# Transformer stages ending in paged attention and a routed expert layer

A Trainium2 kernel in raw Bass, and a series of changes to it. Each change is traced through the code, then its result is given.

The kernel runs token mixing with normalization, an attention stage, two gated feed-forward stages, a second attention stage, a linear memory stage, paged attention and a routed expert stage, one after another on the tensor, scalar and vector queues. Sync loads inputs and weights, GpSimd gathers cache rows, the tensor engine multiplies and transposes into the eight banks of `ps`, and the scalar and vector engines copy and transform the results into `work`, `wmid` and `prep`. In the paged stage the tensor loop walks 32 blocks in groups of four: `scores` fills banks 2 and 3, `turn` transposes the probabilities of the first 128 keys, `turn_last` transposes the last 32 keys of each of the group's four blocks into bank 6, and `values` sums into bank 7. The scalar engine exponentiates, copies bank 6 into `plastT` and bank 7 into `oT`, while the vector engine scales and normalizes. All ordering between engines comes from named semaphores that count completed instructions.

## The inputs

The reference program's inputs, by name, type and shape:

~~~text
x: float32 [32, 32, 256]
itok_B_1_198: int32 [32]
itok_B_0_7: int32 [32]
cond_1: float32 [32, 1]
itok_Bx257_0_4111: int32 [32, 257]
itok_B_37_3939: int32 [32]
L0_cond_weights: float32 [200, 32, 32]
L0_attn_ln_g: float32 [256]
L0_attn_ln_b: float32 [256]
L0_attn_Wq: float32 [256, 256]
L0_attn_bq: float32 [256]
L0_attn_Wk: float32 [256, 256]
L0_attn_bk: float32 [256]
L0_attn_Wv: float32 [256, 256]
L0_attn_bv: float32 [256]
L0_attn_Wo: float32 [256, 256]
L0_attn_bo: float32 [256]
L0_cond2_Wg: float32 [256, 1024]
L0_cond2_Wu: float32 [256, 1024]
L0_cond2_Wd: float32 [1024, 256]
L0_cond2_Ag: float32 [8, 256, 16]
L0_cond2_Bg: float32 [8, 16, 1024]
L0_cond2_Au: float32 [8, 256, 16]
L0_cond2_Bu: float32 [8, 16, 1024]
L0_cond2_Ad: float32 [8, 1024, 16]
L0_cond2_Bd: float32 [8, 16, 256]
L0_ffn_w_gate: float32 [1024, 256]
L0_ffn_w_up: float32 [1024, 256]
L0_ffn_w_down: float32 [256, 1024]
L1_cond_Wq: float32 [256, 256]
L1_cond_Wk: float32 [256, 256]
L1_cond_Wv: float32 [256, 256]
L1_cond_Wo: float32 [256, 256]
L1_attn_Wq: float32 [256, 256]
L1_attn_Wk: float32 [256, 256]
L1_attn_Wv: float32 [256, 256]
L1_attn_Wo: float32 [256, 256]
L1_attn_bank_weights: float32 [16, 4]
L1_attn_memories: float32 [4, 16, 16, 16]
L1_attn_memory_norms: float32 [4, 16, 16]
L1_cond2_Wq: float32 [256, 256]
L1_cond2_Wk: float32 [128, 256]
L1_cond2_Wv: float32 [128, 256]
L1_cond2_Wo: float32 [256, 256]
L1_cond2_q_norm_scale: float32 [32]
L1_cond2_k_norm_scale: float32 [32]
L1_cond2_k_blocks: float32 [4112, 4, 16, 32]
L1_cond2_v_blocks: float32 [4112, 4, 16, 32]
L1_ffn_Wr: float32 [16, 256]
L1_ffn_bias: float32 [16]
L1_ffn_Wg: float32 [16, 256, 128]
L1_ffn_Wu: float32 [16, 256, 128]
L1_ffn_Wd: float32 [16, 128, 256]
L1_ffn_sWg: float32 [256, 128]
L1_ffn_sWu: float32 [256, 128]
L1_ffn_sWd: float32 [128, 256]
~~~

## The kernel

This version passes the check below. Parts that the changes do not touch are left out, as marked.

~~~python
from contextlib import ExitStack
import numpy as np
import concourse.bass as bass
from concourse import mybir
F32 = mybir.dt.float32
I32 = mybir.dt.int32
U32 = mybir.dt.uint32
ALU = mybir.AluOpType
ACT = mybir.ActivationFunctionType
AXX = mybir.AxisListType.X
P = 128
B, S, D = 32, 32, 256
T = B * S
KC = D // P
NT = T // P
HALF = T // 2
NH, HD = 16, 16
HID = 1024
NAD, RANK = 8, 16
NBANK = 4
NE = 16
GRP, PHD = 4, 32
BLK, WIN, NSLOT = 16, 128, 257
NKEY = WIN + S
NU = (NKEY + BLK - 1) // BLK + 1
KVROWS = 16 * NSLOT * BLK
NGT = B + B * S // P
NWR = 3
NEG = -1.0e30
BIG = float(2 ** 17)
STEP = float(2 ** 100)
PI = float(np.pi)
def constants():
# ... lines 34 to 37 left out
    c["causal"] = np.tile(m, (1, NH))
# ... lines 39 to 67 left out
def chunks(w):
    k = w.shape[0] // P
    return w.reshape(k, P, -1).transpose(1, 0, 2).reshape(P, -1)
def rows(v):
    return np.broadcast_to(v.reshape(1, -1), (P, v.size))
def layout(i):
# ... lines 74 to 88 left out
    z[:64] = np.tile(bw, (NBANK, 1))
# ... lines 90 to 128 left out
    f["wL"] = np.concatenate([chunks(i["L1_attn_Wq"].T), chunks(i["L1_attn_Wo"].T),
                              bdm.reshape(P, -1), nrc.reshape(P, -1)], axis=1)
    wq = i["L1_cond2_Wq"].reshape(GRP, 2, PHD, D).transpose(1, 0, 2, 3).reshape(D, D)
    wo = i["L1_cond2_Wo"].reshape(D, GRP, 2, PHD).transpose(0, 2, 1, 3).reshape(D, D)
    proj = np.concatenate([wq, i["L1_cond2_Wk"], i["L1_cond2_Wv"]], axis=0).T
    f["wP"] = np.concatenate([chunks(proj), chunks(wo.T)], axis=1)
    kv = [i["L1_cond2_" + n].transpose(0, 2, 1, 3).reshape(KVROWS, GRP * PHD) for n in ("k_blocks", "v_blocks")]
    f["cache"] = np.concatenate(kv, axis=1)
    gate = np.concatenate([i["L1_ffn_Wg"].transpose(1, 0, 2).reshape(D, -1), i["L1_ffn_sWg"]], axis=1)
    up = np.concatenate([i["L1_ffn_Wu"].transpose(1, 0, 2).reshape(D, -1), i["L1_ffn_sWu"]], axis=1)
    down = np.concatenate([i["L1_ffn_Wd"].reshape(-1, D), i["L1_ffn_sWd"]], axis=0)
    f["wR"] = chunks(i["L1_ffn_Wr"].T)
    f["wE"] = np.concatenate([chunks(gate), chunks(up), chunks(down)], axis=1)
    return f, at
def program(nc, small_at, x_tok_d, x_feat_d, mix_table, small_d, ints_d, wA_d, wB_d, wF_d, wG_d, wL_d, wP_d,
            cache, wR_d, wE_d, out):
    new_kv = nc.dram_tensor("new_kv", [T, 2 * P], F32).ap()
    route_d = nc.dram_tensor("route", [NE, T], F32).ap()
    with ExitStack() as ctx:
        sems = {}
        def sem(name):
            if name not in sems:
                sems[name] = ctx.enter_context(nc.semaphore(name))
            return sems[name]
        def sb(name, cols, dt=F32):
            return ctx.enter_context(nc.sbuf_tensor(name, [P, cols], dt))
        small = sb("small", small_d.shape[1])
        ints = sb("ints", ints_d.shape[1], I32)
        xT = sb("xT", KC * T)[:, :].rearrange("p (c t) -> p c t", c=KC)
        wbig = sb("wbig", wF_d.shape[1] + wG_d.shape[1])
        wmid = sb("wmid", wA_d.shape[1] + wB_d.shape[1] + wL_d.shape[1])
        wpage = wbig[:, wE_d.shape[1]:wE_d.shape[1] + wP_d.shape[1]]
        wrt = sb("wrt", wR_d.shape[1])
        work = sb("work", 21504)
        prep = sb("prep", 2048)
        prepi = sb("prepi", 640, I32)
        ps = ctx.enter_context(nc.psum_tensor("ps", [P, 8, 512], F32))
        def const(name):
            a, b = small_at[name]
            return small[:, a:b]
        def cut(t, at, n):
            return t[:, at:at + n]
        ident = const("ident")
        xnT = cut(work, 0, 2048).rearrange("p (c t) -> p c t", c=KC)
        attT = xnT
        yT = cut(work, 2048, 2048).rearrange("p (c t) -> p c t", c=KC)
        kpar = cut(work, 4096, 4096).rearrange("p (c a t) -> p c a t", c=KC, a=2)
        qT = cut(work, 8192, 2048).rearrange("p (c t) -> p c t", c=KC)
        scor = cut(work, 10240, 1536).rearrange("p (r x) -> p r x", r=3)
        prob = cut(work, 11776, 1536).rearrange("p (r x) -> p r x", r=3)
        vpar = cut(work, 13312, 4096).rearrange("p (g a h d) -> p g a h d", g=NT, a=2, h=8)
        pdiag = cut(work, 17408, 4096).rearrange("p (r h q) -> p r h q", r=2, h=NH)
        x_tok = cut(work, 4096, 2048).rearrange("p (g f) -> p g f", g=NT)
        xn_tok = cut(work, 6144, 2048).rearrange("p (g f) -> p g f", g=NT)
        mix_w = cut(work, 8192, 256).rearrange("p (g f) -> p g f", g=NT)
        at = [0]
        def small_buf(n):
            at[0] += n
            return cut(prep, at[0] - n, n)
        stats = small_buf(NT * 6).rearrange("p (g s) -> p g s", g=NT)
        meanvar = small_buf(NT * 2).rearrange("p (g s) -> p g s", g=NT)
        rstd = small_buf(NT)
        ati = [0]
        def int_buf(n):
            ati[0] += n
            return cut(prepi, ati[0] - n, n)
        mix_rows = int_buf(NT)
        admask = small_buf(B)
        temps = small_buf(NT)
        amax = small_buf(NT * NH).rearrange("p (g h) -> p g h", g=NT)
# ... lines 199 to 219 left out
        class Attention:
            def __init__(self, tag, inp, w_at, in_ready, load, biased, out_to):
                self.tag, self.inp, self.in_ready, self.load, self.biased, self.out_to = (
                    tag, inp, in_ready, load, biased, out_to)
                w = cut(wmid, w_at, 2048).rearrange("p (m c o) -> p m c o", m=4, c=KC)
                self.wq, self.wk, self.wv, self.wo = [w[:, m] for m in range(4)]
            def s(self, name):
                return sem(self.tag + "_" + name)
# ... lines 228 to 362 left out
            def scalar(self, act):
                s = self.s
                for c in range(KC):
                    for n in range(2):
                        act.wait_ge(s("q_done"), 2 * c + n + 1)
                        bias = const("bq")[:, c:c + 1] if self.biased else 0.0
                        nc.scalar.activation(qT[:, c, n * HALF:(n + 1) * HALF], ps[:, 4 + 2 * c + n, :], ACT.Identity,
                                             bias=bias).then_inc(s("q_kept"), 1)
                def keep_output(g):
                    act.wait_ge(s("pv_done"), g + 1)
                    nc.scalar.activation(attT[:, :, g * P:(g + 1) * P],
                                         ps[:, 4 + g % 4, 0:D].rearrange("p (c t) -> p c t", c=KC),
                                         ACT.Copy).then_inc(s("o_kept"), 1)
                for g in range(NT):
                    act.wait_ge(s("shifted"), g + 1)
# ... lines 378 to 384 left out
        class Gated:
            def __init__(self, tag, inp, gate, up, down, nj, in_ready, load, lora=None, routed=0, add=True,
                         out_to=None, extra_tensor=None, extra_vector=None, extra_scalar=None):
                self.tag, self.inp, self.gate, self.up, self.down, self.nj = tag, inp, gate, up, down, nj
                self.in_ready, self.load, self.lora, self.routed = in_ready, load, lora, routed
                self.add, self.out_to = add, out_to
                self.extra_tensor, self.extra_vector, self.extra_scalar = extra_tensor, extra_vector, extra_scalar
                self.units = [(n, j) for n in range(2) for j in range(nj)]
            def s(self, name):
                return sem(self.tag + "_" + name)
            def acc(self, n, oc):
                return ps[:, oc if self.lora else 2 * n + oc, :]
            def tensor(self, pe):
# ... lines 398 to 429 left out
                for i, (n, j) in enumerate(self.units):
# ... lines 431 to 434 left out
                    for m, w in enumerate((self.gate, self.up)):
# ... lines 436 to 439 left out
                        if self.lora:
                            mm = nc.tensor.matmul(o, self.lora["second"][m][:, j * P:(j + 1) * P],
                                                  zlow[:, m, n * HALF:(n + 1) * HALF], start=False, stop=True)
                        mm.then_inc(s("gate_done" if m == 0 else "up_done"), 1)
                    if self.extra_tensor:
                        self.extra_tensor(pe, i)
# ... lines 446 to 485 left out
            def scalar(self, act):
                s = self.s
                for i, (n, j) in enumerate(self.units):
                    act.wait_ge(s("gate_done"), i + 1)
                    if i >= 2:
                        act.wait_ge(s("h_ready"), i - 1)
                    dst = rawact[:, i % 2, :] if self.routed else gated[:, i % 2, :]
                    nc.scalar.activation(dst, ps[:, 4 + 2 * (i % 2), :], ACT.Silu).then_inc(
                        s("raw_ready" if self.routed else "act_ready"), 1)
                    if self.extra_scalar:
                        self.extra_scalar(act, i)
# ... lines 497 to 510 left out
        def tmp(n, rows=B):
            tmp_at[0] += n
            return work[0:rows, tmp_at[0] - n:tmp_at[0]]
# ... lines 514 to 529 left out
        def row(name, n=None):
            c = const(name)[0:B, :]
            return c if n is None else c[:, 0:n]
# ... lines 533 to 569 left out
            def from_tensor():
                dve.wait_ge(sem("prep_spread"), 1)
                return nc.vector.tensor_copy(key_row, ps[:, 3, 0:NGT])
# ... lines 573 to 612 left out
        N_PREP = sum(1 for _ in prep_steps(None))
        N_SPREAD = 8 + NU + 9 + 9 + 4
        PREP_A = 5
# ... lines 616 to 618 left out
            def run(n):
                for _ in range(n):
                    step = next(steps, None)
                    if step is None:
                        return
                    if done[0] == 0:
                        dve.wait_ge(sem("ld_ints"), 16)
                    else:
                        dve.wait_ge(sem("prep_step"), done[0])
                    step().then_inc(sem("prep_step"), 1)
                    done[0] += 1
# ... lines 630 to 641 left out
        LIN = [(c, n) for c in range(KC) for n in range(2)]
        MEM = [(m, n, c) for m in range(NBANK) for n in range(2) for c in range(KC)]
        def lin_tensor(pe):
# ... lines 645 to 657 left out
            def memories(u):
                m, n, c = MEM[u]
                pe.wait_ge(sem("lin_scaled"), u + 1)
                nc.tensor.matmul(ps[:, 2 * c + n, :], bdm[:, m, c, :], sigq[:, u % 4, :],
                                 start=(m == 0), stop=(m == NBANK - 1)).then_inc(sem("lin_mem"), 1)
            pe.wait_ge(sem("lin_share"), 2)
            for u, (m, n, c) in enumerate(MEM):
                if u >= 4:
                    pe.wait_ge(sem("lin_scaled"), u - 3)
                nc.tensor.matmul(ps[:, 4 + u % 4, :], sel[0:NBANK * NH, m, c, :], rnorm[:, n * HALF:(n + 1) * HALF],
                                 start=True, stop=True).then_inc(sem("lin_spread"), 1)
                if u >= 2:
                    memories(u - 2)
# ... lines 671 to 678 left out
        def lin_vector(dve):
# ... lines 680 to 682 left out
            nc.vector.tensor_reduce(csum, c4, AXX, ALU.add).then_inc(sem("lin_coef"), 1)
            nc.vector.tensor_reduce(cactive, const("norm_all")[nb], AXX, ALU.add).then_inc(sem("lin_coef"), 1)
            dve.wait_ge(sem("lin_coef"), 2)
            nc.vector.reciprocal(rms[nb, 6:7], csum).then_inc(sem("lin_coef"), 1)
# ... lines 687 to 690 left out
            def sigma(u):
                c, n = LIN[u]
                dve.wait_ge(sem("lin_exp"), u + 1)
                nc.vector.scalar_tensor_tensor(sig[:, c, n * HALF:(n + 1) * HALF], ps[:, 4 + u, :], 0.0,
                                               expo[:, u % 2, :], ALU.max, ALU.add).then_inc(sem("lin_sig"), 1)
# ... lines 696 to 722 left out
        def lin_scalar(act):
            nb = slice(0, NBANK * NH)
            act.wait_ge(sem("prep_step"), N_PREP)
            nc.scalar.activation(rms[nb, 8:12], rms[nb, 8:12], ACT.Exp).then_inc(sem("lin_cexp"), 1)
# ... lines 727 to 733 left out
            for u, (c, n) in enumerate(LIN):
                nc.scalar.activation(comb[:, c, n * HALF:(n + 1) * HALF], ps[:, 2 * c + n, :],
                                     ACT.Copy).then_inc(sem("lin_comb"), 1)
        qmask = cut(work, 0, 8192).rearrange("p (b g h t) -> p b g h t", b=B, g=GRP, h=2)
        newkv = cut(work, 8192, 2048).rearrange("p (g f) -> p g f", g=NT)
        kT = cut(work, 10240, 640).rearrange("p (b j) -> p b j", b=4)
        kv = cut(work, 11264, NGT * 256).rearrange("p (i f) -> p i f", i=NGT)
        raw = cut(wmid, 0, 3072).rearrange("p (g k f) -> p g k f", g=NT, k=12)
        qtok = cut(wmid, 3072, 2048).rearrange("p (g f) -> p g f", g=NT)
        rot = cut(wmid, 5120, 768).rearrange("p (m k f) -> p m k f", m=4, k=12)
        sqr = cut(work, 0, 3072).rearrange("p (g f) -> p g f", g=NT)
        pT = cut(wmid, 0, 1024).rearrange("p (b a q) -> p b a q", b=4, a=2)
        plast = cut(wmid, 1024, 256).rearrange("p (a b j) -> p a b j", a=2, b=4)
        plastT = cut(wmid, 1280, 1024).rearrange("p (a b q) -> p a b q", a=2, b=4)
        psc = cut(wmid, 2304, 640).rearrange("p (r a j) -> p r a j", r=2, a=2)
        pex = cut(wmid, 5120, 640).rearrange("p (r a j) -> p r a j", r=2, a=2)
        pmk = cut(wmid, 5888, 320).rearrange("p (r j) -> p r j", r=2)
        pst = small_buf(B * 6).rearrange("p (b x) -> p b x", b=B)
        oT = cut(wmid, 3072, 2048).rearrange("p (h t) -> p h t", h=2)
        cT = cut(work, 0, 2048).rearrange("p (c t) -> p c t", c=KC)
        page_w = cut(wpage, 0, 1024).rearrange("p (c o) -> p c o", c=KC)
        page_wo = cut(wpage, 1024, 512).rearrange("p (c o) -> p c o", c=KC)
        gsc = small_buf(KC * PHD).rearrange("p (a f) -> p a f", a=2)
        def page_tensor(pe):
            pe.wait_ge(sem("ld_wP"), 16)
            pe.wait_ge(sem("lin_out"), 4)
            for g in range(NT):
                for k in range(KC):
# ... lines 762 to 772 left out
            pe.wait_ge(sem("page_qm"), 16)
            def keys(q4):
                pe.wait_ge(sem(f"overlay{q4}"), 16 * 5)
                if q4:
                    pe.wait_ge(sem("page_kT"), 2 * q4)
                for j in range(4):
                    nc.tensor.transpose(ps[:, 0, j * P:(j + 1) * P], kv[:, 4 * q4 + j, 0:P], ident)
                nc.tensor.transpose(ps[:, 1, 0:P], kv[:, B + q4, 0:P], ident).then_inc(sem("page_k"), 1)
            def scores(b):
                pe.wait_ge(sem("page_kT"), 2 * (b // 4) + 2)
                if b >= 2:
                    pe.wait_ge(sem("page_scaled"), b - 1)
                for a in range(2):
                    mm = nc.tensor.matmul(ps[:, 2 + b % 2, a * NKEY:(a + 1) * NKEY],
                                          qmask[:, b, 2 * a:2 * a + 2, :, :].rearrange("p g h t -> p (g h t)"),
                                          kT[:, b % 4, :], start=True, stop=True)
                mm.then_inc(sem("page_scores"), 1)
            def turn(b):
                pe.wait_ge(sem("page_norm"), 2 * (b + 1))
                if b >= 2:
                    pe.wait_ge(sem("page_pT"), b - 1)
                for a in range(2):
                    tr = nc.tensor.transpose(ps[:, 4 + b % 2, a * P:(a + 1) * P], pex[:, b % 2, a, 0:P], ident)
                tr.then_inc(sem("page_turned"), 1)
            def turn_last(q4):
                if q4:
                    pe.wait_ge(sem("page_lT"), 4 * q4)
                for a in range(2):
                    tr = nc.tensor.transpose(ps[:, 6, a * P:(a + 1) * P],
                                             plast[:, a, :, :].rearrange("p b j -> p (b j)"), ident)
                tr.then_inc(sem("page_lturned"), 1)
            def values(q4):
                pe.wait_ge(sem("page_lT"), 4 * q4 + 4)
                pe.wait_ge(sem("page_pT"), 4 * q4 + 4)
                if q4:
                    pe.wait_ge(sem("page_o"), q4)
                for g in range(GRP):
                    o = slice(32 * g, 32 * g + 32)
                    q = slice((g % 2) * 64, (g % 2) * 64 + 64)
                    v = slice(P + 32 * g, P + 32 * g + 32)
                    nc.tensor.matmul(ps[o, 7, 0:256].rearrange("p (b q) -> p b q", b=4), kv[:, B + q4, v],
                                     plastT[:, g // 2, :, q], start=True, stop=False)
                    for j in range(4):
                        mm = nc.tensor.matmul(ps[o, 7, 64 * j:64 * j + 64], kv[:, 4 * q4 + j, v], pT[:, j, g // 2, q],
                                              start=False, stop=(j == 3))
                mm.then_inc(sem("page_pv"), 1)
            for b in range(B + 2):
                if b < B:
                    if b % 4 == 0:
                        keys(b // 4)
                    scores(b)
                if 1 <= b <= B:
                    turn(b - 1)
                if b >= 4 and b % 4 == 0:
                    turn_last(b // 4 - 1)
                if b >= 4 and b % 4 == 1:
                    values(b // 4 - 1)
            pe.wait_ge(sem("page_o"), B // 4)
            for c in range(KC):
                for n in range(2):
                    for k in range(KC):
                        mm = nc.tensor.matmul(ps[:, 2 * c + n, :], page_wo[:, k, c * P:(c + 1) * P],
                                              oT[:, k, n * HALF:(n + 1) * HALF], start=(k == 0), stop=(k == KC - 1))
                    mm.then_inc(sem("page_wo"), 1)
        def page_vector(dve):
            tt, stt = nc.vector.tensor_tensor, nc.vector.scalar_tensor_tensor
            nc.vector.tensor_scalar(gsc[:, 0, :], const("qscale"), 1.0, None, ALU.add).then_inc(sem("page_gain"), 1)
            nc.vector.tensor_scalar(gsc[:, 1, :], const("kscale"), 1.0, None, ALU.add).then_inc(sem("page_gain"), 1)
            for g in range(NT):
                dve.wait_ge(sem("page_raw"), 3 * g + 3)
# ... lines 843 to 872 left out
            for n in range(2):
                dve.wait_ge(sem("page_qt"), n + 1)
                for g in range(GRP):
                    nc.vector.tensor_scalar(qmask[:, 16 * n:16 * n + 16, g, 0, :],
                                            ps[:, n, :].rearrange("p (b t) -> p b t", t=S),
                                            const("quad")[:, g:g + 1], None, ALU.mult).then_inc(sem("page_qm"), 1)
            def before(b):
                stt(pmk[:, b % 2, :], const("jstep"), thr[:, b:b + 1], const("band"), ALU.subtract, ALU.min)\
                    .then_inc(sem("page_mask"), 1)
                dve.wait_ge(sem("page_mask"), b + 1)
                dve.wait_ge(sem("page_scores"), b + 1)
                stt(psc[:, b % 2], ps[:, 2 + b % 2, 0:2 * NKEY].rearrange("p (a j) -> p a j", a=2), 1.0 / 16,
                    pmk[:, b % 2:b % 2 + 1, :].to_broadcast([P, 2, NKEY]), ALU.mult, ALU.add).then_inc(sem("page_scaled"), 1)
                dve.wait_ge(sem("page_scaled"), b + 1)
                nc.vector.tensor_reduce(pst[:, b, 0:2], psc[:, b % 2], AXX, ALU.max, negate=True)\
                    .then_inc(sem("page_max"), 1)
            def after(b):
                dve.wait_ge(sem("page_exp"), 2 * b + 2)
                nc.vector.reciprocal(pst[:, b, 4:6], pst[:, b, 2:4]).then_inc(sem("page_rec"), 1)
                dve.wait_ge(sem("page_rec"), b + 1)
                r = pst[:, b, 4:6].unsqueeze(2)
                if b % 4 == 0 and b:
                    dve.wait_ge(sem("page_lturned"), b // 4)
                x = pex[:, b % 2]
                tt(plast[:, :, b % 4, :], x[:, :, P:NKEY], r.to_broadcast([P, 2, S]), ALU.mult).then_inc(sem("page_norm"), 1)
                tt(x[:, :, 0:P], x[:, :, 0:P], r.to_broadcast([P, 2, P]), ALU.mult).then_inc(sem("page_norm"), 1)
            def keep(b):
                dve.wait_ge(sem("page_turned"), b + 1)
                if b % 4 == 0 and b:
                    dve.wait_ge(sem("page_pv"), b // 4)
                nc.vector.tensor_copy(pT[:, b % 4], ps[:, 4 + b % 2, 0:2 * P].rearrange("p (a q) -> p a q", a=2))\
                    .then_inc(sem("page_pT"), 1)
            for b in range(B + 2):
# ... lines 906 to 915 left out
        def page_scalar(act):
            for g in range(NT):
                act.wait_ge(sem("page_proj"), g + 1)
                nc.scalar.activation(sqr[:, g, :], ps[:, g, 0:3 * P], ACT.Square).then_inc(sem("page_raw"), 1)
                nc.scalar.activation(raw[:, g].rearrange("p k f -> p (k f)"), ps[:, g, 0:3 * P], ACT.Copy)\
                    .then_inc(sem("page_raw"), 1)
                nc.scalar.activation(newkv[:, g, P:2 * P], ps[:, g, 3 * P:4 * P], ACT.Copy).then_inc(sem("page_raw"), 1)
            act.wait_ge(sem("page_ms"), NT + 1)
            nc.scalar.activation(rms[:, :], rms[:, :], ACT.Sqrt).then_inc(sem("page_sqrt"), 1)
            for n in range(2):
                act.wait_ge(sem("page_qt"), 2 + n + 1)
                for g in range(GRP):
                    nc.scalar.activation(qmask[:, 16 * n:16 * n + 16, g, 1, :],
                                         ps[:, 2 + n, :].rearrange("p (b t) -> p b t", t=S), ACT.Copy,
                                         scale=const("quad")[:, g:g + 1]).then_inc(sem("page_qm"), 1)
            def keep_last(q4):
                act.wait_ge(sem("page_lturned"), q4 + 1)
                if q4:
                    act.wait_ge(sem("page_pv"), q4)
                for j in range(4):
                    nc.scalar.activation(plastT[:, :, j, :], ps[:, 6, 0:2 * P].rearrange("p (a q) -> p a q", a=2),
                                         ACT.Copy, scale=const("quad")[:, j:j + 1]).then_inc(sem("page_lT"), 1)
            def keep_output(q4):
                act.wait_ge(sem("page_pv"), q4 + 1)
                nc.scalar.activation(oT[:, :, q4 * P:(q4 + 1) * P].rearrange("p h (b t) -> p b h t", b=4),
                                     ps[:, 7, 0:256].rearrange("p (b h t) -> p b h t", b=4, h=2),
                                     ACT.Copy).then_inc(sem("page_o"), 1)
            for b in range(B):
                if b % 4 == 0:
                    act.wait_ge(sem("page_k"), b // 4 + 1)
                    if b:
                        act.wait_ge(sem("page_scores"), b)
                    nc.scalar.activation(kT[:, :, 0:P], ps[:, 0, :].rearrange("p (b j) -> p b j", b=4), ACT.Copy)\
                        .then_inc(sem("page_kT"), 1)
                    nc.scalar.activation(kT[:, :, P:NKEY], ps[:, 1, 0:P].rearrange("p (b j) -> p b j", b=4), ACT.Copy)\
                        .then_inc(sem("page_kT"), 1)
                act.wait_ge(sem("page_max"), b + 1)
                if b >= 2:
                    act.wait_ge(sem("page_turned"), b - 1)
                    act.wait_ge(sem("page_norm"), 2 * b - 2)
                for a in range(2):
                    nc.scalar.activation(pex[:, b % 2, a, :], psc[:, b % 2, a, :], ACT.Exp, bias=pst[:, b, a:a + 1],
                                         accum_out=pst[:, b, 2 + a:3 + a]).then_inc(sem("page_exp"), 1)
                if b % 4 == 0 and b:
                    keep_last(b // 4 - 1)
                if b % 4 == 2 and b > 2:
                    keep_output(b // 4 - 1)
            keep_last(B // 4 - 1)
            keep_output(B // 4 - 1)
        wr = wrt[:, :].rearrange("p (c e) -> p c e", c=KC)
        routew = work[0:NE, 9728:9728 + T]
        r0 = 2048
        logit = cut(work, r0, P).rearrange("p (g e) -> p g e", g=NT)
        prb = cut(work, r0 + 128, P).rearrange("p (g e) -> p g e", g=NT)
        wgt = cut(work, r0 + 256, P).rearrange("p (g e) -> p g e", g=NT)
        oh = cut(work, r0 + 384, P).rearrange("p (g e) -> p g e", g=NT)
        best = cut(work, r0 + 512, 64).rearrange("p (g x) -> p g x", g=NT)
        bidx = cut(work, r0 + 576, 64).rearrange("p (g x) -> p g x", g=NT)
        rst = cut(work, r0 + 640, 64).rearrange("p (g x) -> p g x", g=NT)
        bidxu = int_buf(64).rearrange("p (g x) -> p g x", g=NT)
        def route_tensor_first(pe):
            pe.wait_ge(sem("ld_wR"), 16)
            pe.wait_ge(sem("page_out"), 4)
            for g in range(NT):
                for k in range(KC):
                    mm = nc.tensor.matmul(ps[:, 2, g * NE:(g + 1) * NE], cT[:, k, g * P:(g + 1) * P], wr[:, k, :],
                                          start=(k == 0), stop=(k == KC - 1))
            mm.then_inc(sem("route_logit"), 1)
        def route_tensor(pe, i):
            if i != 1:
                return
            pe.wait_ge(sem("route_w"), 1)
            for g in range(NT):
                tr = nc.tensor.transpose(ps[0:NE, 2 + g // 4, (g % 4) * P:(g % 4 + 1) * P], wgt[:, g, :], ident)
                if g % 4 == 3:
                    tr.then_inc(sem("route_turned"), 1)
        def route_vector(dve):
# ... lines 993 to 995 left out
            def link(ins):
                ins.then_inc(sem("route_step"), 1)
                step[0] += 1
                dve.wait_ge(sem("route_step"), step[0])
# ... lines 1000 to 1011 left out
            link(nc.vector.tensor_copy(bidx, bidxu))
            e3 = const("e16").unsqueeze(1).to_broadcast([P, NT, NE])
            link(tt(oh, e3, bc(bidx[:, :, 0]), ALU.is_equal))
            link(tt(wgt, e3, bc(bidx[:, :, 1]), ALU.is_equal))
# ... lines 1016 to 1023 left out
        def route_scalar(act):
            act.wait_ge(sem("route_shift"), 1)
            nc.scalar.activation(prb, logit, ACT.Exp).then_inc(sem("route_exp"), 1)
        att_a = Attention("attA", xnT, 0, ("mix_out", 4), "ld_wA", True, xT)
        att_b = Attention("attB", xT, 2048, ("ffnB_out", 4), "ld_wB", False, yT)
        def weights(base, *shapes):
            got = []
            for k, n in shapes:
                got.append(cut(wbig, base, k * n).rearrange("p (k n) -> p k n", k=k))
                base += k * n
            return got
        ag, au, wgA, wuA, bg, bu, wdA, adn, bd = weights(
            0, (KC, P), (KC, P), (KC, HID), (KC, HID), (1, HID), (1, HID), (HID // P, D), (HID // P, P), (1, D))
        wgB, wuB, wdB = weights(wF_d.shape[1], (KC, HID), (KC, HID), (HID // P, D))
        moe_cols = (NE + 1) * P
        wgE, wuE, wdE = weights(0, (KC, moe_cols), (KC, moe_cols), (NE + 1, D))
        lora = {"first": [ag, au], "second": [bg[:, 0, :], bu[:, 0, :]], "down_first": adn, "down_second": bd[:, 0, :]}
        state = {}
        def prep_vector(per_unit):
            def run(dve, i):
                if "prep" not in state:
                    state["prep"] = prep_run(dve)
                state["prep"](per_unit)
            return run
        def prep_tensor(pe, i):
            if i != -(-N_SPREAD // PREP_A) + 1:
                return
            pe.wait_ge(sem("prep_step"), N_SPREAD)
            nc.tensor.transpose(ps[:, 3, 0:B], krow[:, 0:P], ident[0:B, 0:B])
            nc.tensor.matmul(ps[:, 3, B:NGT], last32.rearrange("p q j -> p (q j)"), row("seqdiv"), start=True, stop=True)
            nc.tensor.matmul(ps[:, 3, 64:64 + 3 * B * NWR], row("ones"), spread.rearrange("p k b s -> p (k b s)"),
                             start=True, stop=True).then_inc(sem("prep_spread"), 1)
        def angles_scalar(act, i):
            if i != 15:
                return
            act.wait_ge(sem("prep_step"), N_PREP)
            nc.scalar.activation(sinb.rearrange("p g f -> p (g f)"), ang[:, :], ACT.Sin).then_inc(sem("rope_ready"), 1)
            nc.scalar.activation(cosb.rearrange("p g f -> p (g f)"), angc[:, :], ACT.Sin).then_inc(sem("rope_ready"), 1)
        ffn_a = Gated("ffnA", xT, wgA, wuA, wdA, HID // P, ("attA_out", 4), "ld_wF", lora=lora, add=False, out_to=yT,
                      extra_tensor=prep_tensor, extra_vector=prep_vector(PREP_A))
        ffn_b = Gated("ffnB", yT, wgB, wuB, wdB, HID // P, ("ffnA_out", 4), "ld_wG", add=True, out_to=xT,
                      extra_vector=prep_vector(6), extra_scalar=angles_scalar)
        moe = Gated("moe", cT, wgE, wuE, wdE, NE + 1, ("page_out", 4), "ld_wE", routed=NE, add=True, out_to=xT,
                    extra_tensor=route_tensor)
        block = ctx.enter_context(nc.Block())
        @block.sync
        def _(sp):
            for name, dst, src in (("ld_ints", ints, ints_d), ("ld_small", small, small_d)):
                sp.dma_start(dst[:, :], src).then_inc(sem(name), 16)
            sp.dma_start(x_tok.rearrange("p g f -> p (g f)"), x_tok_d).then_inc(sem("ld_x_tok"), 16)
            sp.dma_start(wmid[:, 0:2048], wA_d).then_inc(sem("ld_wA"), 16)
            sp.dma_start(xT.rearrange("p c t -> p (c t)"), x_feat_d).then_inc(sem("ld_x_feat"), 16)
            n = wF_d.shape[1]
            sp.dma_start(wbig[:, 0:n], wF_d).then_inc(sem("ld_wF"), 16)
            sp.dma_start(wbig[:, n:n + wG_d.shape[1]], wG_d).then_inc(sem("ld_wG"), 16)
            sp.dma_start(wmid[:, 2048:4096], wB_d).then_inc(sem("ld_wB"), 16)
            sp.dma_start(wmid[:, 4096:4096 + wL_d.shape[1]], wL_d).then_inc(sem("ld_wL"), 16)
            sp.dma_start(wrt[:, :], wR_d).then_inc(sem("ld_wR"), 16)
            sp.wait_ge(sem("ffnB_out"), 4)
            sp.dma_start(wpage, wP_d).then_inc(sem("ld_wP"), 16)
            sp.dma_start(wbig[:, 0:wE_d.shape[1]], wE_d).then_inc(sem("ld_wE"), 16)
            for g in range(NT):
                sp.wait_ge(sem("page_rot"), 4 * g + 4)
                sp.wait_ge(sem("page_raw"), 3 * g + 3)
                sp.dma_start(new_kv[g * P:(g + 1) * P, :], newkv[:, g, :]).then_inc(sem("page_new"), 16)
            sp.wait_ge(sem("route_kept"), 2)
            sp.dma_start(route_d[:, :], routew[:, :]).then_inc(sem("route_stored"), 16)
            sp.wait_ge(sem("route_stored"), 16)
            for n in range(2):
                for e in range(NE):
                    r = n * NE + e
                    if r >= 4:
                        old = r - 4
                        sp.wait_ge(sem("moe_act_ready"), (old // NE) * (NE + 1) + old % NE + 1)
                    sp.dma_start(share[:, r % 4, :], route_d[e:e + 1, n * HALF:(n + 1) * HALF].to_broadcast([P, HALF]))\
                        .then_inc(sem(f"share{r % 4}"), 16)
            for n in range(2):
                sp.wait_ge(sem("moe_out"), 2 * n + 2)
                sp.dma_start(out.rearrange("(c p) t -> p c t", p=P)[:, :, n * HALF:(n + 1) * HALF],
                             xT[:, :, n * HALF:(n + 1) * HALF]).then_inc(sem("stored"), 16)
            sp.wait_ge(sem("stored"), 32)
        @block.gpsimd
        def _(pool):
            def gather(dst, table, rows, bound=None):
                return nc.gpsimd.indirect_dma_start(
                    dst, None, table, bass.IndirectOffsetOnAxis(ap=rows.bitcast(U32), axis=0),
                    **({} if bound is None else {"bounds_check": bound, "oob_is_err": False}))
            pool.wait_ge(sem("mix_rows"), 1)
            for g in range(NT):
                gather(mix_w[:, g, :], mix_table, mix_rows[:, g:g + 1]).then_inc(sem("mix_gather"), 16)
            nc.gpsimd.memset(vpar.rearrange("p g a h d -> p (g a h d)"), 0.0).then_inc(sem("zeroed"), 1)
            nc.gpsimd.memset(pdiag.rearrange("p r h q -> p (r h q)"), 0.0).then_inc(sem("zeroed"), 1)
            pool.wait_ge(sem("attB_out"), 4)
            pool.wait_ge(sem("prep_step"), N_PREP)
            order = [t for q4 in range(B // 4) for t in [B + q4] + list(range(4 * q4, 4 * q4 + 4))]
            for t in order:
                gather(kv[:, t, :], cache, key_rowi[:, t:t + 1]).then_inc(sem("cached"), 16)
            pool.wait_ge(sem("cached"), 16 * NGT)
            pool.wait_ge(sem("page_new"), 16 * NT)
            for n, t in enumerate(order):
                gather(kv[:, t, :], new_kv, new_rowi[:, t:t + 1], T - 1).then_inc(sem(f"overlay{n // 5}"), 16)
            moe.gpsimd(pool)
        @block.scalar
        def _(act):
            act.wait_ge(sem("mix_var"), 1)
            nc.scalar.activation(rstd[:, :], rstd[:, :], ACT.Sqrt).then_inc(sem("mix_sqrt"), 1)
            att_a.scalar(act)
            ffn_a.scalar(act)
            ffn_b.scalar(act)
            att_b.scalar(act)
            lin_scalar(act)
            page_scalar(act)
            route_scalar(act)
            moe.scalar(act)
        @block.vector
        def _(dve):
            dve.wait_ge(sem("ld_ints"), 16)
            dve.wait_ge(sem("ld_small"), 16)
            nc.vector.tensor_scalar(mix_rows, ints[:, 0:NT], 32.0, const("chan"), ALU.mult, ALU.add)\
                .then_inc(sem("mix_rows"), 1)
            nc.vector.tensor_scalar(admask[:, :], ints[:, 2 * NT:2 * NT + B], const("adapter"), None, ALU.is_equal)\
                .then_inc(sem("masks"), 1)
            nc.vector.tensor_scalar(temps[:, :], const("temp"), 4.0, 0.25, ALU.min, ALU.mult).then_inc(sem("masks"), 1)
            for g in range(NT):
                dve.wait_ge(sem("mixed"), (g | 1) + 1)
                m = ps[:, g // 2, (g % 2) * D:(g % 2 + 1) * D]
                nc.vector.bn_stats(stats[:, g, :], m).then_inc(sem("mix_stats"), 1)
                dve.wait_ge(sem("mix_stats"), g + 1)
                nc.vector.bn_aggr(meanvar[:, g, :], stats[:, g, :]).then_inc(sem("mix_aggr"), 1)
            dve.wait_ge(sem("mix_aggr"), NT)
            nc.vector.tensor_scalar(rstd[:, :], meanvar[:, :, 1], 1e-5, None, ALU.add).then_inc(sem("mix_var"), 1)
            dve.wait_ge(sem("mix_sqrt"), 1)
            nc.vector.reciprocal(rstd[:, :], rstd[:, :]).then_inc(sem("mix_rstd"), 1)
            dve.wait_ge(sem("mix_rstd"), 1)
            for g in range(NT):
                nc.vector.tensor_scalar(xn_tok[:, g, :], ps[:, g // 2, (g % 2) * D:(g % 2 + 1) * D],
                                        meanvar[:, g, 0:1], rstd[:, g:g + 1], ALU.subtract, ALU.mult)\
                    .then_inc(sem("mix_norm"), 1)
            for c in range(KC):
                for h in range(2):
                    dve.wait_ge(sem("mix_turned"), 2 * c + h + 1)
                    nc.vector.tensor_scalar(xnT[:, c, h * HALF:(h + 1) * HALF], ps[:, 4 + 2 * c + h, :],
                                            const("ln_g")[:, c:c + 1], const("ln_b")[:, c:c + 1], ALU.mult, ALU.add)\
                        .then_inc(sem("mix_out"), 1)
            att_a.vector(dve)
            dve.wait_ge(sem("masks"), 2)
            ffn_a.vector(dve)
            ffn_b.vector(dve)
            att_b.vector(dve)
            lin_vector(dve)
            page_vector(dve)
            route_vector(dve)
            moe.vector(dve)
        @block.tensor
        def _(pe):
            pe.wait_ge(sem("ld_x_tok"), 16)
            pe.wait_ge(sem("mix_gather"), 16 * NT)
            for g in range(NT):
                for j in range(4):
                    q = slice(32 * j, 32 * j + 32)
                    mm = nc.tensor.matmul(ps[q, g // 2, (g % 2) * D:(g % 2 + 1) * D], mix_w[q, g, :], x_tok[q, g, :],
                                          start=True, stop=True)
                mm.then_inc(sem("mixed"), 1)
            pe.wait_ge(sem("ld_small"), 16)
            for c in range(KC):
                for g in range(NT):
                    pe.wait_ge(sem("mix_norm"), g + 1)
                    tr = nc.tensor.transpose(ps[:, 4 + 2 * c + g // 4, (g % 4) * P:(g % 4 + 1) * P],
                                             xn_tok[:, g, c * P:(c + 1) * P], ident)
                    if g % 4 == 3:
                        tr.then_inc(sem("mix_turned"), 1)
            att_a.tensor(pe)
            ffn_a.tensor(pe)
            ffn_b.tensor(pe)
            att_b.tensor(pe)
            lin_tensor(pe)
            page_tensor(pe)
            route_tensor_first(pe)
            moe.tensor(pe)
def kernel(**inputs):
    import concourse.bacc as _bacc
    from concourse.bass_utils import run_bass_kernel_spmd as _run
    nc = _bacc.Bacc("TRN2", target_bir_lowering=False, num_devices=1)
    arrays, args = {}, []
    packed, small_at = layout({k: np.asarray(v) for k, v in inputs.items()})
    for name in ("x_tok", "x_feat", "mix_table", "small", "ints", "wA", "wB", "wF", "wG", "wL", "wP", "cache", "wR", "wE"):
        a = np.ascontiguousarray(packed[name])
        arrays[f"in_{name}_dram"] = a
        args.append(nc.dram_tensor(f"in_{name}_dram", a.shape, mybir.dt.from_np(a.dtype), kind="ExternalInput").ap())
    args.append(nc.dram_tensor("out_0_dram", (D, T), F32, kind="ExternalOutput").ap())
    program(nc, small_at, *args)
    r = _run(nc, [arrays], core_ids=[0])
    return r.results[0]["out_0_dram"].T.reshape(B, S, D)
~~~

## The check

Each version is built for the chip and then run in the instruction-level simulator with its race detector on. The run must end, and the outputs must be finite and agree with the reference within bounds. A version can fail by a data race (a PSUM bank conflict among them), a semaphore race, a deadlock, NaN or inf, wrong values, a read of memory that it has not written, or a refusal by the build. The simulator fills memory that was never written with NaN and refuses most reads of bytes that still belong to an earlier tile.

## Change 1, to the kernel above

~~~diff
--- before.py
+++ after.py
@@ -796,7 +796,7 @@
                 tr.then_inc(sem("page_turned"), 1)
             def turn_last(q4):
                 if q4:
-                    pe.wait_ge(sem("page_lT"), 4 * q4)
+                    pe.wait_ge(sem("page_lT"), q4)
                 for a in range(2):
                     tr = nc.tensor.transpose(ps[:, 6, a * P:(a + 1) * P],
                                              plast[:, a, :, :].rearrange("p b j -> p (b j)"), ident)
~~~

The change lowers the wait in `turn_last` on `page_lT` from `4 * q4` to `q4`. Two things are to be checked: whether all four `keep_last(q4 - 1)` activations have read `ps` bank 6 before `turn_last(q4)` writes it again, and whether `values(q4 - 1)`, with its own `page_lT` wait, stands ahead of `turn_last(q4)` on the tensor queue for every `q4`.

`keep_last(q4 - 1)` issues four activations, j = 0 to 3. Each reads `ps[:, 6, 0:2 * P]` and adds 1 to `page_lT`, so bank 6 has been read in full when the count is 4 * q4. The lowered wait passes at q4; for q4 = 1 that is one copy of four. By itself this line no longer protects bank 6.

The tensor loop calls `turn_last(b // 4 - 1)` at b = 4, 8, ..., 32 and `values(b // 4 - 1)` at b = 5, 9, ..., 33. So `values(q4 - 1)` stands at b = 4 * q4 + 1, three trips ahead of `turn_last(q4)` at b = 4 * q4 + 4. Its first line waits for `page_lT` at 4 * (q4 - 1) + 4 = 4 * q4, the very count removed.

The Trainium skill's PSUM page states that matmuls start and complete in program order, and a transpose is a matmul. The bank 6 transposes therefore start behind that wait for q4 = 1 to 7, and q4 = 0 has no earlier `keep_last` and skips the wait in both versions.

Verdict: it passes the check.

Result: the version passed the check.

## Change 2, to the kernel above

~~~diff
--- before.py
+++ after.py
@@ -802,7 +802,7 @@
                                              plast[:, a, :, :].rearrange("p b j -> p (b j)"), ident)
                 tr.then_inc(sem("page_lturned"), 1)
             def values(q4):
-                pe.wait_ge(sem("page_lT"), 4 * q4 + 4)
+                pe.wait_ge(sem("page_lT"), q4 + 1)
                 pe.wait_ge(sem("page_pT"), 4 * q4 + 4)
                 if q4:
                     pe.wait_ge(sem("page_o"), q4)
~~~

The change lowers the wait in `values` on `page_lT` from `4 * q4 + 4` to `q4 + 1`. Two things are to be checked: whether all four `plastT` copies of `keep_last(q4)` are complete before the matmuls of `values(q4)` read them, and whether `turn_last` still writes `ps` bank 6 only after the preceding group's copies have read it.

`keep_last(0)` writes `plastT[:, :, j, :]` for j = 0 to 3 and adds 1 to `page_lT` per copy, so the count is 1 once j = 0 is complete and 4 once all are. `values(0)`, at b = 5, now waits for 1. Its first matmul reads `plastT[:, g // 2, :, q]`, which spans all four j.

The other waits ahead of it do not cover j = 1 to 3. `page_pT` counts vector copies into `pT`, and `page_o` is skipped at q4 = 0. `turn(4)` waits for `page_norm` at 10, which rests on `page_exp` at 10; those exponentials stand before `keep_last(0)` on the scalar queue. The matmul can thus read `plastT` for j = 1 while that activation is still writing it, and take old `wmid` contents.

`turn_last(q4)` still waits for `page_lT` at 4 * q4, the count after the fourth copy of `keep_last(q4 - 1)`, so bank 6 is rewritten only after its readers. The break is the unordered read of `plastT` in `wmid`.

Verdict: it fails with a data race.

Result: the version failed with a data race.

~~~text
RaceCondition: Single-core race (core 0)
READ(wmid) without proper synchronization with prior op WRITE(wmid) which is Activation instruction #134, but this READ is only synchronized with Activation instructions through #133.
Prior Instruction I-843 : ACT Activation out=[dt.float32@wmid_set+1408:[[6272, 128], [512, 2], [1, 128]]] in=[dt.float32@ps_set+3072:[[4096, 128], [1, 256]], 0, dt.float32@small_set+644:[[3244, 128], [1, 1]], 0] func=ActivationFunctionType.Copy  update:S[page_lT]++1
Current Instruction I-4309 :  PE Matmult wait:S[page_pT]>=4 out=[dt.float32@ps_set+3584:[[4096, 32], [1, 256]]] in=[dt.float32@wmid_set+1280:[[6272, 128], [128, 4], [1, 64]], dt.float32@work_set+19584:[[21504, 128], [1, 32]]] start_tensor_calc=True stop_tensor_calc=False tile_size=(128, 32) tile_position=(0, 0) 
~~~

## Change 3, on top of change 1

~~~diff
--- before.py
+++ after.py
@@ -744,9 +744,10 @@
         sqr = cut(work, 0, 3072).rearrange("p (g f) -> p g f", g=NT)
         pT = cut(wmid, 0, 1024).rearrange("p (b a q) -> p b a q", b=4, a=2)
         plast = cut(wmid, 1024, 256).rearrange("p (a b j) -> p a b j", a=2, b=4)
-        plastT = cut(wmid, 1280, 1024).rearrange("p (a b q) -> p a b q", a=2, b=4)
-        psc = cut(wmid, 2304, 640).rearrange("p (r a j) -> p r a j", r=2, a=2)
-        pex = cut(wmid, 5120, 640).rearrange("p (r a j) -> p r a j", r=2, a=2)
+        plastT = cut(wmid, 1280, 256).rearrange("p (a q) -> p a q", a=2)
+        psc = cut(wmid, 1536, 640).rearrange("p (r a j) -> p r a j", r=2, a=2)
+        pex = cut(wmid, 2176, 640).rearrange("p (r a j) -> p r a j", r=2, a=2)
+        pmask = cut(wmid, 2816, 320 - 64).rearrange("p (r j) -> p r j", r=1) if False else None
         pmk = cut(wmid, 5888, 320).rearrange("p (r j) -> p r j", r=2)
         pst = small_buf(B * 6).rearrange("p (b x) -> p b x", b=B)
         oT = cut(wmid, 3072, 2048).rearrange("p (h t) -> p h t", h=2)
@@ -802,19 +803,18 @@
                                              plast[:, a, :, :].rearrange("p b j -> p (b j)"), ident)
                 tr.then_inc(sem("page_lturned"), 1)
             def values(q4):
-                pe.wait_ge(sem("page_lT"), 4 * q4 + 4)
+                pe.wait_ge(sem("page_lT"), q4 + 1)
                 pe.wait_ge(sem("page_pT"), 4 * q4 + 4)
                 if q4:
                     pe.wait_ge(sem("page_o"), q4)
-                for g in range(GRP):
-                    o = slice(32 * g, 32 * g + 32)
-                    q = slice((g % 2) * 64, (g % 2) * 64 + 64)
-                    v = slice(P + 32 * g, P + 32 * g + 32)
-                    nc.tensor.matmul(ps[o, 7, 0:256].rearrange("p (b q) -> p b q", b=4), kv[:, B + q4, v],
-                                     plastT[:, g // 2, :, q], start=True, stop=False)
-                    for j in range(4):
-                        mm = nc.tensor.matmul(ps[o, 7, 64 * j:64 * j + 64], kv[:, 4 * q4 + j, v], pT[:, j, g // 2, q],
-                                              start=False, stop=(j == 3))
+                for j in range(4):
+                    for g in range(GRP):
+                        o = ps[32 * g:32 * g + 32, 7, 64 * j:64 * j + 64]
+                        q = slice((g % 2) * 64, (g % 2) * 64 + 64)
+                        v = slice(P + 32 * g, P + 32 * g + 32)
+                        nc.tensor.matmul(o, kv[:, 4 * q4 + j, v], pT[:, j, g // 2, q], start=True, stop=False)
+                        mm = nc.tensor.matmul(o, kv[32 * j:32 * j + 32, B + q4, v], plastT[32 * j:32 * j + 32, g // 2, q],
+                                              start=False, stop=True)
                 mm.then_inc(sem("page_pv"), 1)
             for b in range(B + 2):
                 if b < B:
@@ -932,9 +932,8 @@
                 act.wait_ge(sem("page_lturned"), q4 + 1)
                 if q4:
                     act.wait_ge(sem("page_pv"), q4)
-                for j in range(4):
-                    nc.scalar.activation(plastT[:, :, j, :], ps[:, 6, 0:2 * P].rearrange("p (a q) -> p a q", a=2),
-                                         ACT.Copy, scale=const("quad")[:, j:j + 1]).then_inc(sem("page_lT"), 1)
+                nc.scalar.activation(plastT, ps[:, 6, 0:2 * P].rearrange("p (a q) -> p a q", a=2), ACT.Copy)\
+                    .then_inc(sem("page_lT"), 1)
             def keep_output(q4):
                 act.wait_ge(sem("page_pv"), q4 + 1)
                 nc.scalar.activation(oT[:, :, q4 * P:(q4 + 1) * P].rearrange("p h (b t) -> p b h t", b=4),
~~~

The change makes `plastT` a single unmasked copy per group, feeds it to 32-row matmuls in `values`, lowers that function's `page_lT` wait to `q4 + 1`, and moves `psc` and `pex`. Two things are to be checked: whether each full-row and 32-row matmul pair builds and sums correctly in `ps` bank 7, and whether the new `wmid` columns are free of live data, `raw` included.

For each j and g, a full-row matmul with `start=True` writes `ps[32 * g:32 * g + 32, 7, 64 * j:64 * j + 64]`, and a 32-row matmul with `start=False` adds to it. Both operands of the second begin at partition 32 * j, so each pair by itself adds up. For g = 0, the 32-row matmul of j = 0 uses rows 0 to 31 and that of j = 1 uses rows 32 to 63. Both write 64 columns of bank 7 in partitions 0 to 31.

Seven matmuls stand between these two, but no semaphore wait: all of `values`' waits stand above the loops. The Trainium skill's PSUM page says that different row tiles cannot access one bank at the same time, that software must keep them apart, and that such writes of one tiling mode to one bank and quadrant raise a collision. Start order alone does not separate matmuls that overlap in flight.

In `wmid`, `plastT`, `psc` and `pex` now take columns 1280 to 2815, inside the 1280 to 2943 that `plastT` and `psc` already took from `raw`; `pT`, `plast`, `oT` and `pmk` lie outside. The failure is the unordered pair in bank 7.

Verdict: it fails with a data race.

Result: the version failed with a data race.

~~~text
PsumBankConflict: PSUM bank conflict (core 0): PE WRITE(ps) and the earlier PE WRITE(ps) both use PSUM bank 7, partitions 0-31, and nothing orders them: the earlier instruction is PE instruction #1271 and engine PE is only synchronized with PE instructions through #1267. PSUM collision: two Tensor Engine matmuls from different row tiles (stationary operands at SBUF partitions 0 and 32, tiling mode 32x32) write the same PSUM bank quadrant (partitions 0-31 and 0-31) without ordering. The PE array runs different row tiles of one tiling mode concurrently; on trn2 this is NRT error 1004 (PSUM_COLLISION) at 4 or more fp32 columns per matmul and silently wrong sums at 1-2 columns. Order the two with a semaphore wait, or put them on different banks. (neuron-cc's scheduler fences such pairs, in a pass concourse does not run; Tile serializes the accesses to each PSUM bank.)
[cut]
~~~
